# A change to a kernel

A Trainium2 kernel in Tile for eight cores. Each change is traced through the code before it is run; then its result is given, and at the end why.

## The reference

~~~python
import numpy as np
import jax
import jax.numpy as jnp
def _softmax(x, axis=-1):
    return jax.nn.softmax(x, axis=axis)
def _gelu(x):
    return jax.nn.gelu(x, approximate=True)
def _silu(x):
    return jax.nn.silu(x)
def _sigmoid(x):
    return jax.nn.sigmoid(x)
def _layernorm(x, axis=-1, eps=1e-5):
    m = jnp.mean(x, axis=axis, keepdims=True)
    v = jnp.var(x, axis=axis, keepdims=True)
    return (x - m) / jnp.sqrt(v + eps)
def _scatter_add(tgt, idx, src, axis=0):
    return tgt.at[idx].add(src)
def _segment_sum(src, seg, n):
    return jax.ops.segment_sum(src, seg, n)
kernel_name = 'mk_rec_standalone_d1_rec_572006'
def setup_float32(seed: int = 0):
    np.random.seed(seed)
    _w = jnp.asarray
    def _rec_inputs():
        import jax
        import jax.numpy as jnp
        _rk = jax.random.key(0)
        r_x = -0.000520686 + 1.00062 * jax.random.normal(jax.random.fold_in(_rk, 1), (1024, 512), jnp.float32)
        return r_x
    r_x = _rec_inputs()
    def _L0_rec_setup():
        import jax, jax.numpy as jnp
        import numpy as np
        FEATURE_SIZE = 512
        MODEL_SIZE = 512
        EMBEDDING_SIZE = 64
        BATCH = 4096
        key = jax.random.key(0)
        k_x, k_w, k_lw, k_lb = jax.random.split(key, 4)
        x = jax.random.normal(k_x, (BATCH, FEATURE_SIZE), dtype=jnp.float32)
        weight = jax.random.uniform(k_w, (EMBEDDING_SIZE, FEATURE_SIZE, MODEL_SIZE), dtype=jnp.float32)
        bound = 1.0 / np.sqrt(FEATURE_SIZE)
        lin_w = jax.random.uniform(k_lw, (MODEL_SIZE, FEATURE_SIZE), dtype=jnp.float32, minval=-bound, maxval=bound)
        lin_b = jax.random.uniform(k_lb, (MODEL_SIZE,), dtype=jnp.float32, minval=-bound, maxval=bound)
        return {'x': x, 'weight': weight, 'lin_w': lin_w, 'lin_b': lin_b}
    _L0_rec_all = _L0_rec_setup()
    _L0_rec_in = {k: v for k, v in _L0_rec_all.items() if k in ('weight', 'lin_w', 'lin_b', )}
    del _L0_rec_all
    return {
        "r_x": r_x,
        "L0_rec_weight": _L0_rec_in["weight"],
        "L0_rec_lin_w": _L0_rec_in["lin_w"],
        "L0_rec_lin_b": _L0_rec_in["lin_b"],
    }
def reference_float32(r_x, L0_rec_weight, L0_rec_lin_w, L0_rec_lin_b):
    import jax
    import jax.numpy as jnp
    def _L0_rec_ref(x, weight, lin_w, lin_b):
        import jax, jax.numpy as jnp
        import numpy as np
        FEATURE_SIZE = 512
        MODEL_SIZE = 512
        EMBEDDING_SIZE = 64
        BATCH = 4096
        out_lin = x @ lin_w.T + lin_b
        xv = jnp.einsum('bf,efm->bem', x, weight)
        zp = jnp.einsum('bf,efm->bem', jnp.square(x), jnp.square(weight))
        interaction = 0.5 * jnp.sum(jnp.square(xv) - zp, axis=1)
        return out_lin + interaction
    y = _L0_rec_ref(r_x, L0_rec_weight, L0_rec_lin_w, L0_rec_lin_b)
    return y
def setup_inputs():
    return {k: jnp.asarray(v).astype(jnp.bfloat16) for k, v in setup_float32(0).items()}
def reference(**inputs):
    out = reference_float32(**{k: v.astype(jnp.float32) for k, v in inputs.items()})
    return jax.tree.map(lambda v: v.astype(jnp.bfloat16), out)
~~~

## The kernel

This version passes the check below.

~~~python
from concourse import mybir
from concourse.masks import make_identity
BF = mybir.dt.bfloat16
F32 = mybir.dt.float32
ALU = mybir.AluOpType
ACTF = mybir.ActivationFunctionType
ENG = mybir.EngineType
M = 64
E = 64
NB = 8
EC = 8
NC = E // EC
WP = ((4, 5), (6, 7), (2, 3))
POOL_W = (4, 5, 6, 7)
POOL_SQ = (4, 5, 6, 7)
ACT_W = (0, 1, 2, 3)
DVE_W = (0, 1, 2, 3)
def input_shard_spec():
    ax = ("core_a", "core_b", "hbm")
    return {
        "L0_rec_weight": (None, None, ax),
        "L0_rec_lin_w": (ax, None),
        "L0_rec_lin_b": (ax,),
    }
def kernel(tc, ins, outs):
    nc = tc.nc
    x, w, lw, lb = (ins[k] for k in ("r_x", "L0_rec_weight", "L0_rec_lin_w", "L0_rec_lin_b"))
    out = outs[0]
    with (
        tc.sbuf_pool(name="const", bufs=1) as cp,
        tc.sbuf_pool(name="work", bufs=4) as wp,
        tc.sbuf_pool(name="squares", bufs=16) as sp,
        tc.sbuf_pool(name="mid", bufs=8) as mp,
        tc.sbuf_pool(name="mid2", bufs=6) as mp2,
        tc.sbuf_pool(name="w2", bufs=2) as qp,
        tc.sbuf_pool(name="held", bufs=2) as hp,
        tc.psum_pool(name="ps", bufs=7) as pp,
        tc.psum_pool(name="ps1", bufs=1) as pp1,
    ):
        ident = cp.tile([128, 128], BF, name="ident")
        half = cp.tile([128, 128], BF, name="half")
        zt = cp.tile([128, 256], BF, name="zt")
        xb = [cp.tile([128, 512], BF, name=f"xb{t}") for t in range(NB)]
        wt = [cp.tile([128, EC, 4, M], BF, name=f"wt{k}") for k in range(NC)]
        tw = [[cp.tile([128, EC, 2, M], BF, name=f"tw{g}_{i}") for i in range(4)] for g in range(len(WP))]
        lwn = cp.tile([M, 512], BF, name="lwn")
        bias = cp.tile([128, M], BF, name="bias")
        xT = [cp.tile([128, 4, 128], BF, name=f"xT{t}") for t in range(NB)]
        x2T = [cp.tile([128, 4, 128], BF, name=f"x2T{t}") for t in range(NB)]
        sx = [[cp.tile([128, 2, 128], BF, name=f"sx{i}_{j}") for j in range(4)] for i in range(NB // 2)]
        lwT = cp.tile([128, 4, M], BF, name="lwT")
        s2 = cp.tile([128, 4, M], BF, name="s2")
        wacc = cp.tile([128, 4 * M], F32, name="wacc")
        waccp = cp.tile([128, 4 * M], F32, name="waccp")
        sq0 = [cp.tile([128, EC, M], BF, name=f"sq0_{t}") for t in range(NB)]
        qd = [cp.tile([128, EC, M], BF, name=f"qd{i}") for i in range(3)]
        accb = cp.tile([128, 4, M], BF, name="accb")
        r2 = cp.tile([128, NB, M], F32, name="r2")
        res = cp.tile([128, NB, M], BF, name="res")
        every = cp.tile([128, NB, 8, M], BF, name="every")
        lz = pp1.tile([128, NB, M], F32, name="lz")
        tiny = cp.tile([128, 1], F32, name="tiny")
        V = nc.vector
        xv = x.rearrange("(t p) f -> t p f", p=128)
        def load_w(k, a, b):
            nc.sync.dma_start(
                out=wt[k][:, a:b].rearrange("p e c m -> p e (c m)"),
                in_=w[k * EC + a:k * EC + b].rearrange("e (p c) m -> p e (c m)", c=4),
            )
        def load_x(t):
            nc.sync.dma_start(out=xb[t][:], in_=xv[t])
        V.memset(zt[:], 0.0)
        with tc.manual_schedule(engines={ENG.SP}):
            load_x(0)
            load_w(0, 0, 2)
            load_w(0, 2, 4)
            load_x(1)
            load_w(0, 4, 8)
            for t in range(2, NB):
                load_x(t)
            for k in range(1, NC):
                load_w(k, 0, EC)
        make_identity(nc, ident[:])
        nc.gpsimd.tensor_scalar_mul(half[:], ident[:], 0.5)
        clk = {"pe": 11800.0, "dve": 11800.0, "act": 11800.0}
        chains = []
        later = []
        room = [450.0]
        LAT = 200.0
        DEP = 127.0
        def push(ops, ready=None, gate=None, prio=5):
            chains.append([clk["pe"] if ready is None else ready, list(ops), gate, prio])
        def dve_now(cost, ready, fn):
            run_dve(ready)
            fn()
            clk["dve"] = max(clk["dve"], ready) + cost
            return clk["dve"]
        def act_now(cost, ready, fn):
            run_act(ready)
            fn()
            clk["act"] = max(clk["act"], ready) + cost
            return clk["act"]
        def run_dve(until):
            while chains:
                ok = [ch for ch in chains if ch[2] is None or ch[2]()]
                if not ok:
                    return
                hit = [ch for ch in ok if ch[0] <= clk["dve"]]
                ch = min(hit, key=lambda c: c[3]) if hit else min(ok, key=lambda c: c[0])
                start = max(clk["dve"], ch[0])
                if start >= until:
                    return
                cost, fn = ch[1].pop(0)
                fn()
                clk["dve"] = start + cost
                ch[0] = clk["dve"] + DEP
                if not ch[1]:
                    chains.remove(ch)
        def run_act(until):
            while True:
                it = min(later, key=lambda c: c[0]) if later else None
                start = max(clk["act"], it[0]) if it else until
                if start < until:
                    later.remove(it)
                    clk["act"] = start + it[1]
                    it[2](clk["act"])
                elif not (until - clk["act"] > room[0] and until < 1e8 and act_extra()):
                    return
        def tick(dt):
            clk["pe"] += dt
            run_act(clk["pe"])
            run_dve(clk["pe"])
        def drain():
            while later or chains:
                n = len(later) + sum(len(c[1]) for c in chains)
                run_act(1e9)
                run_dve(1e9)
                assert n > len(later) + sum(len(c[1]) for c in chains)
        def transpose_x(t):
            ps = pp.tile([128, 512], F32, name="mm")
            pt = ps[:].bitcast(BF)[:, 0:512].rearrange("p (c b) -> p c b", c=4)
            for c in range(4):
                nc.tensor.transpose(pt[:, c], xb[t][:].rearrange("b (p c) -> b c p", c=4)[:, c, :], ident[:])
            if t == 0:
                V.tensor_copy(xT[t][:, 0:2], pt[:, 0:2])
                nc.scalar.copy(xT[t][:, 2:4], pt[:, 2:4])
            else:
                V.tensor_copy(xT[t][:], pt)
        pend = {t: [] for t in range(NB)}
        seen = set()
        def mms(t, k, dst, a=0, b=EC):
            for c in range(4):
                nc.tensor.matmul(dst, xT[t][:, c, :], wt[k][:, a:b, c, :], start=c == 0, stop=c == 3)
        done = [0] * NB
        quad = {}
        run = []
        ran = []
        def quad_ap(t):
            return qd[t % 3][:]
        def add_square(t, ap, ready):
            p = pend[t]
            p.append(ap)
            if t == NB - 2 and t in seen:
                prev = run[-1] if run else quad_ap(t)
                def more(prev=prev):
                    V.tensor_add(nxt[:], prev, ap)
                nxt = mp.tile([128, EC, M], BF, name="s")
                run.append(nxt[:])
                n = len(run)
                push(
                    [(335, lambda: (more(), ran.append(n)))], ready + LAT,
                    lambda: done[t] == 1 and len(ran) == n - 1, 1,
                )
                return
            if len(p) < 4:
                return
            s = [None, None, None]
            def pair(i):
                def f():
                    s[i] = mp.tile([128, EC, M], BF, name="s")
                    V.tensor_add(s[i][:], p[2 * i], p[2 * i + 1])
                return f
            def both():
                if t in quad:
                    s[2] = mp.tile([128, EC, M], BF, name="s")
                else:
                    quad[t] = s[2] = qd[t % 3]
                V.tensor_add(s[2][:], s[0][:], s[1][:])
                done[t] += 1
            pend[t] = []
            ops = [(335, pair(0)), (335, pair(1)), (335, both)]
            if t in seen:
                push(ops + final_ops(t, s), ready + LAT)
            elif t == NB - 1:
                push(ops + [(202, lambda: V.tensor_add(accb[:], s[2][:, 0:4], s[2][:, 4:8]))], ready + LAT)
            else:
                push(ops, ready + LAT)
            seen.add(t)
        def square(t, src, ready, cost=478):
            sq = sp.tile([128, EC, M], BF, name="sq")
            end = act_now(cost, ready, lambda: nc.scalar.activation(sq[:], src, ACTF.Square))
            add_square(t, sq[:], end)
        def std(t, k):
            ps = pp.tile([128, EC, M], F32, name="mm")
            mms(t, k, ps[:])
            square(t, ps[:], clk["pe"] + 1052 + LAT)
        def sums_x(i, eng):
            a1, a2 = xT[2 * i], xT[2 * i + 1]
            S1, S2, S3, S4 = sx[i]
            return [
                (202, lambda: eng.tensor_add(S1[:], a2[:, 0:2], a2[:, 2:4])),
                (202, lambda: eng.tensor_sub(S3[:], a1[:, 0:2], a2[:, 0:2])),
                (202, lambda: eng.tensor_sub(S2[:], S1[:], a1[:, 0:2])),
                (202, lambda: eng.tensor_sub(S4[:], a1[:, 2:4], S2[:])),
            ]
        def sums_w(g):
            ka, kb = WP[g]
            T1, T2, T3, T4 = tw[g]
            b1, b2 = wt[ka], wt[kb]
            return [
                (602, lambda: V.tensor_sub(T1[:], b2[:, :, 0:2], b1[:, :, 0:2])),
                (602, lambda: V.tensor_sub(T3[:], b2[:, :, 2:4], b2[:, :, 0:2])),
                (602, lambda: V.tensor_sub(T2[:], b2[:, :, 2:4], T1[:])),
                (602, lambda: V.tensor_sub(T4[:], b1[:, :, 2:4], T2[:])),
            ]
        def block(i, on_step, single=False):
            t1, t2 = 2 * i, 2 * i + 1
            S1, S2, S3, S4 = sx[i]
            st = [{} for _ in WP]
            def bank(g, nm):
                st[g][nm] = pp.tile([128, EC, M], F32, name="mm")
            def prod(g, nm, lhs, lc, rhs, rc, first):
                ps = st[g][nm]
                for c in range(2):
                    nc.tensor.matmul(
                        ps[:], lhs[:, lc + c, :], rhs[:, :, rc + c, :], start=first and c == 0, stop=c == 1,
                        skip_group_check=True,
                    )
            def snap(g, bk, nm):
                st[g][nm] = mp2.tile([128, EC, M], F32, name="snap")
                st[g][nm + "t"] = act_now(
                    478, clk["pe"] + 526 + LAT, lambda: nc.scalar.copy(st[g][nm][:], st[g][bk][:])
                )
            def combine(g, bk, nm, t):
                c = mp2.tile([128, EC, M], BF, name="cm")
                end = dve_now(
                    602, max(st[g][nm + "t"], clk["pe"]) + LAT,
                    lambda: V.tensor_add(c[:], st[g][bk][:], st[g][nm][:]),
                )
                def sq_of(e):
                    sq = sp.tile([128, EC, M], BF, name="sq")
                    nc.scalar.activation(sq[:], c[:], ACTF.Square)
                    add_square(t, sq[:], e)
                later.append([end + LAT, 520, sq_of])
            late = []
            def step():
                tick(526)
                for f in late:
                    f()
                late.clear()
                on_step()
            if single:
                g, (ka, kb) = 2, WP[2]
                for b in "ABC":
                    bank(g, b)
                prod(g, "A", xT[t1], 0, wt[ka], 0, True)
                snap(g, "A", "a")
                step()
                std(t1, 1)
                tick(1052)
                prod(g, "A", S2, 0, tw[g][1], 0, False)
                snap(g, "A", "b")
                step()
                prod(g, "B", S3, 0, tw[g][2], 0, True)
                step()
                prod(g, "C", xT[t1], 2, wt[ka], 2, True)
                late.append(lambda: combine(g, "C", "a", t1))
                step()
                prod(g, "A", S1, 0, tw[g][0], 0, False)
                snap(g, "A", "u")
                step()
                std(t2, 1)
                tick(1052)
                combine(g, "B", "u", t2)
                prod(g, "A", S4, 0, wt[kb], 2, False)
                square(t1, st[g]["A"][:], clk["pe"] + 526 + LAT)
                step()
                prod(g, "B", xT[t2], 2, tw[g][3], 0, False)
                late.append(lambda: combine(g, "B", "b", t2))
                step()
                return
            G = range(2)
            for g in G:
                bank(g, "A")
                prod(g, "A", xT[t1], 0, wt[WP[g][0]], 0, True)
                snap(g, "A", "a")
                step()
            for g in G:
                bank(g, "B")
                prod(g, "B", S3, 0, tw[g][2], 0, True)
                step()
            for g in G:
                prod(g, "A", S2, 0, tw[g][1], 0, False)
                snap(g, "A", "b")
                step()
            bank(0, "C")
            prod(0, "C", xT[t1], 2, wt[WP[0][0]], 2, True)
            step()
            late.append(lambda: combine(0, "C", "a", t1))
            for g in G:
                prod(g, "A", S1, 0, tw[g][0], 0, False)
                snap(g, "A", "u")
                step()
            bank(1, "C")
            prod(1, "C", xT[t1], 2, wt[WP[1][0]], 2, True)
            late.append(lambda: combine(0, "B", "u", t2))
            step()
            for g in G:
                prod(g, "A", S4, 0, wt[WP[g][1]], 2, False)
                square(t1, st[g]["A"][:], clk["pe"] + 526 + LAT)
                late.append((lambda: combine(1, "B", "u", t2)) if g == 0 else (lambda: combine(1, "C", "a", t1)))
                step()
            for g in G:
                prod(g, "B", xT[t2], 2, tw[g][3], 0, False)
                late.append(lambda g=g: combine(g, "B", "b", t2))
                step()
        def wsum_ops(k, q, eng, wa, first):
            h = qp.tile([128, 4, 4 * M], BF, name="wh" + ("v" if eng is V else "p"))
            h2 = qp.tile([128, 2, 4 * M], BF, name="wh2" + ("v" if eng is V else "p"))
            ops = [
                (602, lambda: eng.tensor_add(h[:], q[0][:], q[1][:])),
                (335, lambda: eng.tensor_add(h2[:], h[:, 0:2], h[:, 2:4])),
            ]
            if first:
                return ops + [(335, lambda: eng.tensor_add(wa[:], h2[:, 0], h2[:, 1]))]
            h3 = qp.tile([128, 4 * M], BF, name="wh3" + ("v" if eng is V else "p"))
            return ops + [
                (202, lambda: eng.tensor_add(h3[:], h2[:, 0], h2[:, 1])),
                (335, lambda: eng.tensor_add(wa[:], wa[:], h3[:])),
            ]
        def pool_wsq(k):
            wk = wt[k][:].rearrange("p e c m -> p e (c m)")
            q = [wp.tile([128, 4, 4 * M], BF, name="wqp") for _ in range(2)]
            for j in range(2):
                nc.gpsimd.tensor_mul(q[j][:], wk[:, 4 * j:4 * j + 4], wk[:, 4 * j:4 * j + 4])
            pool_sum(k, q)
        def pool_sum(k, q):
            for _, f in wsum_ops(k, q, nc.gpsimd, waccp, k == POOL_W[0]):
                f()
        act_q = [(k, j) for k in ACT_W for j in range(2)]
        wsd = [0, 0]
        def act_extra():
            if not act_q or clk["act"] < (15600 if act_q[0][0] else 13500) + 1600 * act_q[0][0]:
                return False
            k, j = act_q.pop(0)
            if j == 0:
                act_extra.q = [(hp if k in POOL_W else wp).tile([128, 4, 4 * M], BF, name="wq") for _ in range(2)]
            wk = wt[k][:].rearrange("p e c m -> p e (c m)")
            nc.scalar.activation(act_extra.q[j][:], wk[:, 4 * j:4 * j + 4], ACTF.Square)
            clk["act"] += 947
            end = clk["act"]
            if j == 1 and k in DVE_W:
                ops = wsum_ops(k, act_extra.q, V, wacc, k == DVE_W[0])
                ops[-1] = (335, lambda f=ops[-1][1]: (f(), wsd.__setitem__(0, wsd[0] + 1)))
                n = DVE_W.index(k)
                push(ops, end + LAT, lambda: wsd[0] == n)
            elif j == 1:
                pool_sum(k, act_extra.q)
                wsd[1] += 1
            return True
        def final_ops(t, s):
            r = {}
            def eight():
                r["e"] = mp.tile([128, EC, M], BF, name="s")
                V.tensor_add(r["e"][:], s[2][:], quad[t][:])
            def halves():
                r["h"] = wp.tile([128, 4, M], BF, name="h")
                V.tensor_add(r["h"][:], r["e"][:, 0:4], r["e"][:, 4:8])
            def red():
                r["r"] = wp.tile([128, M], F32, name="r")
                V.tensor_reduce(
                    r["r"][:], r["h"][:].rearrange("p e m -> p m e"), axis=mybir.AxisListType.X, op=ALU.add
                )
            def scale():
                V.scalar_tensor_tensor(
                    out=r2[:, t], in0=r["r"][:], scalar=0.5, in1=bias[:], op0=ALU.mult, op1=ALU.add
                )
                done[t] += 1
            return [(335, eight), (202, halves), (335, red), (135, scale)]
        ov = out.rearrange("(t p) n -> p t n", p=128)
        def send(cc, sem, a, b):
            ev = every[:, a:b]
            cc.remote_dma_broadcast_einops(ev, res[:, a:b], remote_sem=sem, repeat="R p t f -> S p t R f")
            cc.wait_inc(sem, 16, acquire=[ev])
            nc.sync.dma_start(out=ov[:, a:b, :], in_=ev.rearrange("p t r m -> p t (r m)"))
        def finish(cc, sem, a, b):
            V.tensor_add(res[:, a:b], r2[:, a:b], lz[:, a:b])
            send(cc, sem, a, b)
        with tc.manual_schedule(engines={ENG.PE, ENG.Activation, ENG.DVE, ENG.Pool}):
            nc.scalar.activation(tiny[:], zt[:, 0:1], ACTF.Square)
            nc.scalar.dma_start(out=lwn[:], in_=lw[:, :])
            nc.scalar.dma_start(out=bias[:], in_=lb[None, :].to_broadcast([128, M]))
            def warm(n):
                for _ in range(n):
                    nc.tensor.matmul(
                        lz[:].rearrange("p t m -> p (t m)")[:, 0:256], zt[:, 0:128], zt[:], start=True, stop=True
                    )
            warm(9)
            transpose_x(0)
            for t in range(NB):
                ps = pp.tile([128, EC, M], F32, name="mm")
                if t == 0:
                    warm(2)
                    mms(t, 0, ps[:, 0:2], 0, 2)
                    mms(t, 0, ps[:, 2:4], 2, 4)
                    transpose_x(1)
                    mms(t, 0, ps[:, 4:8], 4, 8)
                else:
                    for u in {1: (2,), 2: (3, 4)}.get(t, (t + 2,)):
                        if u < NB:
                            transpose_x(u)
                    mms(t, 0, ps[:])
                end = act_now(
                    478, clk["pe"] + 1700 + LAT,
                    lambda: nc.scalar.activation(sq0[t][:], ps[:], ACTF.Square),
                )
                if t < NB - 1:
                    add_square(t, sq0[t][:], end)
                if t == 3:
                    push(sums_x(0, V))
                    push(sums_w(2), 20400, None, 1)
                tick((2100, 2000, 1300)[min(t, 2)])
                nc.gpsimd.tensor_mul(x2T[t][:], xT[t][:], xT[t][:])
            psl = pp.tile([128, 512], F32, name="mm")
            pl = psl[:].bitcast(BF)[:, 0:4 * M].rearrange("p (c m) -> p c m", c=4)
            for c in range(4):
                nc.tensor.transpose(
                    pl[:, c], lwn[:].rearrange("m (p c) -> m c p", c=4)[:, c, :], ident[0:M, 0:M]
                )
            V.tensor_copy(lwT[:], pl)
            for k in POOL_SQ:
                pool_wsq(k)
                if POOL_SQ.index(k) < 3:
                    for _, f in sums_x(POOL_SQ.index(k) + 1, nc.gpsimd):
                        f()
            def nothing():
                pass
            with tc.collective(replica_groups=[list(range(8))], shared_outs=[every[:]], sems=4) as cc:
                for i in range(NB // 2):
                    t1, t2 = 2 * i, 2 * i + 1
                    if i < 3:
                        if i == 0:
                            push(sums_w(0), 23500, None, 2)
                            push(sums_w(1), 26800, None, 2)
                        room[0] = 150.0
                        block(i, nothing, True)
                        if i == 2:
                            wsm = qp.tile([128, 4 * M], F32, name="wsm")
                            push([
                                (335, lambda: V.tensor_add(wsm[:], wacc[:], waccp[:])),
                                (202, lambda: V.tensor_scalar_mul(s2[:].rearrange("p c m -> p (c m)"), wsm[:], -0.5)),
                            ], clk["pe"] + 2500, lambda: wsd == [len(DVE_W), len(POOL_W) - len(POOL_SQ)])
                        room[0] = 900.0
                        block(i, nothing)
                        room[0] = 450.0
                        continue
                    count = [0]
                    def skinny():
                        u = count[0]
                        count[0] += 1
                        if u >= NB:
                            return
                        clk["pe"] += 264
                        for c in range(4):
                            nc.tensor.matmul(lz[:, u], xT[u][:, c, :], lwT[:, c, :], start=c == 0, stop=False)
                        for c in range(4):
                            nc.tensor.matmul(lz[:, u], x2T[u][:, c, :], s2[:, c, :], start=False, stop=c == 3)
                    def send_part(sem, a, b):
                        assert all(d == 3 for d in done[a:b]), done
                        finish(cc, cc.sems[sem], a, b)
                    def on_step():
                        skinny()
                        if count[0] == 5:
                            push([(290, lambda: send_part(0, 0, 4))], clk["pe"] + 300, lambda: min(done[0:4]) == 3)
                        if count[0] == 8:
                            push([(203, lambda: send_part(1, 4, 6))], clk["pe"] + 300, lambda: min(done[4:6]) == 3)
                    block(i, on_step)
                    for k in (1, 2, 3):
                        std(t1, k)
                        tick(1052)
                    fin_b = pp.tile([128, 512], F32, name="mm")
                    fin = [fin_b[:, M * j:M * j + M] for j in range(2)]
                    pre = wp.tile([128, 2, M], F32, name="pre")
                    push([(203, lambda: V.tensor_add(
                        pre[:], lz[:, t1:NB], bias[:].unsqueeze(1).to_broadcast([128, 2, M])
                    ))])
                    h6 = wp.tile([128, 4, M], BF, name="h")
                    push(
                        [(202, lambda: V.tensor_add(h6[:], run[3][:, 0:4], run[3][:, 4:8]))],
                        clk["pe"] + 1300, lambda: len(ran) == 4, 1,
                    )
                    def fin_sum(j, parts):
                        for n, p in enumerate(parts):
                            nc.tensor.matmul(fin[j], half[:], p, start=n == 0, stop=n == len(parts) - 1)
                    s01 = mp.tile([128, EC, M], BF, name="s")
                    h01 = wp.tile([128, 4, M], BF, name="h")
                    sq = [sp.tile([128, EC, M], BF, name="sq") for _ in range(3)]
                    for k in (1, 2):
                        ps = pp.tile([128, EC, M], F32, name="mm")
                        mms(t2, k, ps[:])
                        end = act_now(
                            478, clk["pe"] + 1052 + LAT,
                            lambda: nc.scalar.activation(sq[k - 1][:], ps[:], ACTF.Square),
                        )
                        if k == 1:
                            push([
                                (335, lambda: V.tensor_add(s01[:], sq0[t2][:], sq[0][:])),
                                (202, lambda: V.tensor_add(h01[:], s01[:, 0:4], s01[:, 4:8])),
                            ], end + LAT, None, 2)
                        tick(1052)
                    drain()
                    for a, b in ((0, 6), (6, 8)):
                        ps = pp.tile([128, EC, M], F32, name="mm")
                        mms(t2, 3, ps[:, a:b], a, b)
                        nc.scalar.activation(sq[2][:, a:b], ps[:, a:b], ACTF.Square)
                        if a == 0:
                            fin_sum(0, [h6[:, e] for e in range(4)])
                            V.tensor_add(res[:, t1], pre[:, 0], fin[0])
                            send(cc, cc.sems[2], t1, t2)
                    parts = [accb[:, e] for e in range(4)] + [sq[1][:, e] for e in range(8)]
                    parts += [h01[:, e] for e in range(4)] + [sq[2][:, e] for e in range(8)]
                    fin_sum(1, parts)
                    V.tensor_add(res[:, t2], pre[:, 1], fin[1])
                    send(cc, cc.sems[3], t2, NB)
~~~

## The check

Each version is built for the chip and then run in the instruction-level simulator with its race detector on. The run must end, and the outputs must be finite and agree with the reference within bounds. A version can fail by a data race, a semaphore race, a deadlock, NaN or inf, wrong values, a read of memory that it has not written, or a refusal by the build. The simulator fills memory that was never written with NaN and refuses most reads of bytes that still belong to an earlier tile. Tile gives a tile its slot at its first write; tiles of one tag take their slots in the order in which the code first writes them, while other ready work may be reordered; a deadlock over slots is found when the kernel is built. The race detector takes semaphore waits and drains, with what follows from them, as order. Queue order serves between TensorE's matmuls and transposes, except in the row-tile case below; on another engine it does not order a compute instruction's write after an earlier compute instruction's read, whatever the distance. It also counts as data races, when nothing orders them, two engines on one PSUM bank and 32-partition quadrant, reads included; two matmuls from different row tiles of one tiling mode into one bank and quadrant; and two Pool instructions in which different Q7 cores both read or both write the same 16 partitions, the cores being counted from each operand's start partition. A wait on an engine's compute instruction covers its earlier compute instructions. Most reads of SBUF or PSUM bytes last written under another tensor's name are refused, padding included.

## Change 1, to the kernel above

~~~diff
--- before.py
+++ after.py
@@ -11,9 +11,10 @@
 EC = 8
 NC = E // EC
 WP = ((4, 5), (6, 7), (2, 3))
+THIRD = (1, 2)
 POOL_W = (4, 5, 6, 7)
-POOL_SQ = (4, 5, 6, 7)
-ACT_W = (0, 1, 2, 3)
+POOL_SQ = (4, 5, 6)
+ACT_W = (0, 1, 2, 3, 7)
 DVE_W = (0, 1, 2, 3)
 def input_shard_spec():
     ax = ("core_a", "core_b", "hbm")
@@ -350,7 +351,7 @@
         act_q = [(k, j) for k in ACT_W for j in range(2)]
         wsd = [0, 0]
         def act_extra():
-            if not act_q or clk["act"] < (15600 if act_q[0][0] else 13500) + 1600 * act_q[0][0]:
+            if not act_q or clk["act"] < (16250 if act_q[0][0] else 13500) + 1590 * act_q[0][0]:
                 return False
             k, j = act_q.pop(0)
             if j == 0:
@@ -428,7 +429,6 @@
                     add_square(t, sq0[t][:], end)
                 if t == 3:
                     push(sums_x(0, V))
-                    push(sums_w(2), 20400, None, 1)
                 tick((2100, 2000, 1300)[min(t, 2)])
                 nc.gpsimd.tensor_mul(x2T[t][:], xT[t][:], xT[t][:])
             psl = pp.tile([128, 512], F32, name="mm")
@@ -440,8 +440,8 @@
             V.tensor_copy(lwT[:], pl)
             for k in POOL_SQ:
                 pool_wsq(k)
-                if POOL_SQ.index(k) < 3:
-                    for _, f in sums_x(POOL_SQ.index(k) + 1, nc.gpsimd):
+                if POOL_SQ.index(k) < 2:
+                    for _, f in sums_x(POOL_SQ.index(k) + 2, nc.gpsimd):
                         f()
             def nothing():
                 pass
@@ -450,16 +450,24 @@
                     t1, t2 = 2 * i, 2 * i + 1
                     if i < 3:
                         if i == 0:
-                            push(sums_w(0), 23500, None, 2)
-                            push(sums_w(1), 26800, None, 2)
-                        room[0] = 150.0
-                        block(i, nothing, True)
+                            push(sums_w(0), 24400, None, 2)
+                            push(sums_w(1), 27500, None, 2)
+                            push(sums_x(1, V), clk["pe"] + 5000)
+                        room[0] = 300.0
+                        if i in THIRD:
+                            block(i, nothing, True)
+                        else:
+                            for k in (1, 2, 3):
+                                for t in (t1, t2):
+                                    std(t, k)
+                                    tick(1052)
+                            push(sums_w(2))
                         if i == 2:
                             wsm = qp.tile([128, 4 * M], F32, name="wsm")
                             push([
                                 (335, lambda: V.tensor_add(wsm[:], wacc[:], waccp[:])),
                                 (202, lambda: V.tensor_scalar_mul(s2[:].rearrange("p c m -> p (c m)"), wsm[:], -0.5)),
-                            ], clk["pe"] + 2500, lambda: wsd == [len(DVE_W), len(POOL_W) - len(POOL_SQ)])
+                            ], clk["pe"] + 4500, lambda: wsd == [len(DVE_W), len(POOL_W) - len(POOL_SQ)])
                         room[0] = 900.0
                         block(i, nothing)
                         room[0] = 450.0
~~~

### Trace

1. Hunks in order.
- Constants: `THIRD = (1, 2)` is new, `POOL_SQ` loses 7, `ACT_W` gains 7. Tiles: pool `held`, tag `wq`; `waccp`; tag `wqp`.
- `act_extra`: thresholds become 16250 + 1590·k, with 13500 kept for k = 0.
- t loop: the push of `sums_w(2)` (writer of `tw[2]`) at 20400, priority 1, goes.
- Pool loop: `sums_x` for i = 2, 3 only, after k = 4, 5 (`sx[2]`, `sx[3]`).
- Collective loop: `sums_w(0)` at 24400, `sums_w(1)` at 27500, `sums_x(1, V)` at pe + 5000, room 300. i = 0 runs six `std` and then `push(sums_w(2))`; i = 1, 2 run the single block. The `wsm` chain becomes ready at pe + 4500.

2. Space. `held` gets its first tiles: 2 × 4·256·2 = 4096 bytes. Const comes to 118432, work 21504, squares 16384, mid 8192, mid2 18432, w2 16384, held 4096: 203424 bytes. The Trainium skill gives about 208 KiB usable, 212992 bytes. It fits.

3. Does k = 7 reach `waccp` consistently? `k in POOL_W` selects `hp`, two tiles for two halves. At j = 1, 7 is not in `DVE_W`, so `pool_sum(k, act_extra.q)` runs on Pool with SBUF operands only, and `wsd[1] += 1`. The gate expects `[4, 4 - 3]` = [4, 1]. `waccp` is first written at k = 4, earlier in Pool's program. Closed by the count.

4. The emission order of DVE instructions is decided by the clocks in the Python code. `run_dve(until)` emits an op only when `start < until`, so a PE read can be written into the program ahead of its DVE producer. Each moved push must be checked that way. PE clock: 11800 + 2100 + 2000 + 6·1300 = 23700 at i = 0. Six `std` with `tick(1052)` give 30012, where `push(sums_w(2))` happens. `block(0)` has 14 steps of 526, ending at 37376. In `block(1, ..., True)` the first step reaches 37902, and `std(t1, 1); tick(1052)` reaches 38954. Then `prod(g, "A", S2, 0, tw[g][1], 0, False)` reads T2 of `sums_w(2)`, its third op (order T1, T3, T2, T4). Are three ops emitted by `run_dve(38954)`?

5. ACT clock, to date the DVE chains. k0 ends at 16072, k1 at 20650. At t = 6 the gap is 23000 − 22553 = 447, below 450, so nothing runs; k2 ends at 24425. In the i = 0 `std` calls k3's halves go in gaps of 574, ending at 26377 and 28481; k7's first half ends at 30585. So wsum2 is ready at 24625 and wsum3 at 28681. The squares of t = 0 and t = 1 end at 29638 and 31063, so their trees are ready at 29838 and 31263.

6. DVE clock from 24400, with DEP 127, priority 2 first, ties by list order. DVE has no remaining earlier chain by then.
- `sums_w(0)` with wsum2 between: T1 ends 25002, T3 26206, T2 27143, T4 27947.
- `sums_w(1)`: T1 28549, T3 29486, T2 30290, T4 31094, with wsum2's last op and two `sums_x(1)` ops between.
- Then `sums_x(1)` third op 31296, wsum3 31898, `sums_x(1)` last 32100, wsum3 32435, t0 32770, wsum3 32972, t0 33307, wsum3 33642, t0 33977, t1's first pair 34312.

`tw[0]` and `tw[1]` are emitted before `block(0)` reads them: T3 of g = 0 is read after 31064 and T3 of g = 1 after 31590. `sx[1]` is also in time for block 1.

7. `sums_w(2)` is priority 5 and behind those in the list. At 34312 t1's second pair waits for 34439, so T1 starts at 34312 and ends at 34914. It is emitted because step 8's `combine(0, "C", "a", t1)` calls `run_dve(34420)`. Now `combine` takes DVE through `dve_now`, 602 each: 35516, 36118, 36720, 37322, 37924, 38526. Their calls have ready times 34420, 35472, 35998, 36524, 37050, 37576, and the ticks between reach 35272 to 37376. From the second combine on, each of these limits lies below the DVE clock of that moment, so no chain op gets in.

8. At `tick(1052)` to 38954: the DVE clock is 38526. t1's second pair comes first in the list and ends at 38861; T3 starts at 38861 and ends at 39463. The loop returns. T2 is not emitted. Even if t1's pair did not take the place, T3 would start at 38526 and end at 39128, past 38954. T2 would be in time only with both T1 and T3 emitted before the combines, and the list in step 6 leaves room for T1 alone.

So the matmuls on `tw[2][1]` are placed in the program before the `tensor_sub` that first writes that tile. Nothing else writes `tw[2][1]`: the removed push at 20400 was its earlier source. The matmul depends on no earlier write and reads bytes that were never written.

9. `wsm`, briefly. Let S be the PE clock at the push, before `block(2, nothing)`. The chain is ready at S + 4500. The first combine is called at PE S + 4208, ready S + 4408, so the chain is not yet eligible; DVE ends at S + 5010. Step 10's tick to S + 5260 can emit the first op, ending S + 5345, and the second is then ready at S + 5472. The next combine has ready S + 5460: its snapshot ends at S + 4886, earlier than PE's S + 5260. The second op is therefore not emitted, and the combines follow without a gap to S + 8470. Block 3's first step ticks to S + 7890, after which `skinny()` reads `s2[:, c, :]`. `s2` has no write before it: the same kind of fault, met later.

10. Remaining places. `sums_x(2)` and `sums_x(3)` are emitted in Pool's program before the collective loop, so blocks 2 and 3 find their writers. `sx[0]` is pushed at t = 3 and read only after 31064. For k7's second half, room 300 returns in `block(1, ..., True)`, and if no gap were large enough there, room 300 comes again in block 2. Its exact time does not alter step 8.

11. Weighing. Space and the k = 7 sum close. Two reads precede their writers in program order: `tw[2][1]` in block 1 and `s2` in block 3. The first is met earlier and does not depend on a hardware race, since the order is fixed when the program is written and these engines are under `manual_schedule`. A never-written tile holds NaN, and a plain matmul's read of it is itself a failure, so the forecast is a read of unwritten memory. Some uncertainty remains in the hand-summed clocks.

Verdict before the run: it reads memory that it has not written, or goes out of bounds (chance of passing: 7 in 100).

### Result

The version read memory that it had not written, or went out of bounds.

~~~text
concourse.bass_interp.WorkerFailure: Worker process crashed during simulation: 1 (exit code 1), 2 (exit code 1), 3 (exit code 1), 4 (exit code 1), 5 (exit code 1), 6 (exit code 1), 7 (exit code 1), 8 (exit code 1)
Worker 1 raised RuntimeError: Attempt to read data for sbuf tensor tw2_1_149 (id: 34) accessed memory that's uninitialized
(The other workers' errors are in this exception's `raised`, and on stderr.)
~~~

## Trying a fix

Steps 7 and 8 found this fault: `tw2_1` in the message is `tw[2][1]`, the T2 tile of `sums_w(2)`, pushed at priority 5 and written after its matmul in block 1. Priority 1 at that push cures it. The same slip, from 4500, threatens `s2` by step 9, so its chain also moves earlier.

~~~diff
--- before.py
+++ after.py
@@ -462,5 +462,5 @@
                                     std(t, k)
                                     tick(1052)
-                            push(sums_w(2))
+                            push(sums_w(2), None, None, 1)
                         if i == 2:
                             wsm = qp.tile([128, 4 * M], F32, name="wsm")
@@ -468,5 +468,5 @@
                                 (335, lambda: V.tensor_add(wsm[:], wacc[:], waccp[:])),
                                 (202, lambda: V.tensor_scalar_mul(s2[:].rearrange("p c m -> p (c m)"), wsm[:], -0.5)),
-                            ], clk["pe"] + 4500, lambda: wsd == [len(DVE_W), len(POOL_W) - len(POOL_SQ)])
+                            ], clk["pe"] + 2500, lambda: wsd == [len(DVE_W), len(POOL_W) - len(POOL_SQ)], 1)
                         room[0] = 900.0
                         block(i, nothing)
~~~

From DVE clock 30290 the four ops of `sums_w(2)` end near 30892, 32096, 32900 and 33704, before the first combine's limit 34420. The `wsm` pair goes between S + 2500 and S + 4408; its gate needs k = 7's second half, which a gap of about 790 before the `u` snapshot of block 1 admits. No tile is added. The delayed trees of t = 0 and t = 1 are the risk, for the 16 squares slots and the order on `qd`; both seem to hold. Chance of passing: 84 in 100.

The patched version read memory that it had not written, or went out of bounds.

~~~text
concourse.bass_interp.WorkerFailure: Worker process crashed during simulation: 1 (exit code 1), 2 (exit code 1), 3 (exit code 1), 4 (exit code 1), 5 (exit code 1), 6 (exit code 1), 7 (exit code 1), 8 (exit code 1)
Worker 1 raised RuntimeError: Attempt to read data for sbuf tensor s2_187 (id: 72) accessed memory that's uninitialized
(The other workers' errors are in this exception's `raised`, and on stderr.)
~~~

### A second try, on top of the first

The fault on `tw2_1` is gone; `s2_187` is the second read named, so the first patch fell short there. Its gate needs `wsd` at [4, 1], and the 1 likely came too late: k = 7's second half found no gap above `room[0]`. Recounted, the `std` of i = 0 leave gaps of 574 and 201 by turns; at 300 only the larger serve. In block 1, pending squares carry the ACT clock to 41036 against the `u` snapshot's 41258: 222, below 300. The 790 of the first forecast left one square out. Full blocks 0 to 2 ask 900 and also find none. So the chain stays closed until `skinny()` reads `s2`. The change's `room[0] = 300.0` set this off. A repair must place that half before block 2; restoring 150 lets the 201 gap serve.

~~~diff
--- before.py
+++ after.py
@@ -454,5 +454,5 @@
                             push(sums_w(1), 27500, None, 2)
                             push(sums_x(1, V), clk["pe"] + 5000)
-                        room[0] = 300.0
+                        room[0] = 150.0
                         if i in THIRD:
                             block(i, nothing, True)
~~~

With 150, k = 3's halves end at 26377 and 27802 and k = 7's first half at 29705. The ACT clock is then 31742 when the first `b` snapshot asks for 32842; that gap of 1100 exceeds 900, so the second half goes there, ending at 32689. The gate opens well before block 2, and `s2` is written ahead of `skinny()`. The DVE order stays nearly as counted. Errors in the hand count and a fault still hidden in block 3 remain. Chance of passing: 84 in 100.

The patched version passed the check.

The run bears out both reads as cured; it cannot tell 150 from the earlier 2500 and priority 1, and the patched version was not run on a chip. The patch cures: both writers now precede their readers. It gives up the 300 room and the later `wsm` start. The first cause's "from 4500" missed the gate, and the last cause recounts no gap in block 2's single part. The last try's "must place that half before block 2" is too strict: the half only has to be emitted early enough for the gate to open and both `wsm` ops to be emitted before `skinny()` reads `s2`. Calling `drain()` before block 3 would not do that, because `run_act(1e9)` never calls `act_extra`.

## Why change 1 failed

The deciding rule is program order: `run_dve` emits an op only if its start lies below `until`, and a dependency can only reach writers already emitted. Before the change, `push(sums_w(2), 20400, None, 1)` put T2's writer long before any read. A chip would be harmed too: by the code's order, the matmul has no earlier writer to wait for and would accumulate leftover SBUF bytes into bank A.

The second fault follows the same rule through a gate: an op behind a gate is not emitted, whatever its ready time and priority, until the gate's count is reached. That count comes from `act_extra`, which runs only in ACT gaps wider than `room[0]`, so a room value also decides whether the writer exists in time. Before the change there was no k = 7 half to place on ACT, and the gate asked only for `[4, 0]`.

The trace in hindsight. Step 8 decided the first fault, and the first run confirmed its tile. Steps 4 to 8 hold. Step 9 has a false detail: the tick to S + 5260 cannot emit the first `wsm` op, because after k7's first half no ACT gap before block 3 exceeds the room, so `wsd` is still `[4, 0]` and the gate is shut. Its conclusion that `s2` is late still stands, and the run after the first try showed it. Step 10 left k7's second half open and judged only its effect on step 8; for `s2` that half was what mattered. The hand-summed clocks of the last forecast agree with the pass, though a pass does not prove each figure. The patched version still relies on estimated clocks for both writers.

To carry over. When a change moves a producer onto a queue that emits work by an estimated clock, check that all its ops are emitted before the first consumer in program order, and that whatever opens its gate is emitted in time too; a ready time and a priority alone do not guarantee it.
